# A change to a kernel

A Trainium2 kernel in Tile for eight cores. Each change is traced through the code before it is run; then its result is given, and at the end why.

## The inputs

From the reference program:

~~~python
kernel_name = 'mk_conv_preact_d2_conv_nhwc16_8150a6'
_drawn_inputs = setup_float32
def setup_float32(seed: int = 0):
    np.random.seed(seed)
    _w = jnp.asarray
    def _rec_inputs():
        import jax
        import jax.numpy as jnp
        _gk = jax.random.key(0)
        x = -7.109e-05 + 0.9999 * jax.random.normal(jax.random.fold_in(_gk, 1), (64, 256, 256, 16), jnp.float32)
        return x
    x = _rec_inputs()
    def _L0_conv_setup():
        import jax, jax.numpy as jnp
        import numpy as np
        from jax import lax
        N, H, W, C = (64, 256, 256, 16)
        O, K = (16, 3)
        key = jax.random.key(0)
        k_in, k_u, k_v, k_w = jax.random.split(key, 4)
        u = jax.random.normal(k_u, (O, K), dtype=jnp.float32) * np.sqrt(2.0 / (O + K)).astype(np.float32)
        v = jax.random.normal(k_v, (O, K), dtype=jnp.float32) * np.sqrt(2.0 / (O + K)).astype(np.float32)
        w = jax.random.normal(k_w, (O, C), dtype=jnp.float32) * np.sqrt(2.0 / (O + C)).astype(np.float32)
        b = jnp.zeros((O,), dtype=jnp.float32)
        inputs = jax.random.normal(k_in, (N, H, W, C), dtype=jnp.float32)
        return {'inputs': inputs, 'u': u, 'v': v, 'w': w, 'b': b}
    _L0_conv_all = _L0_conv_setup()
    _L0_conv_in = {k: v for k, v in _L0_conv_all.items() if k in ('u', 'v', 'w', 'b', )}
    del _L0_conv_all
    def _L1_conv_setup():
        import jax, jax.numpy as jnp
        import numpy as np
        from jax import lax
        N, H, W, C = (64, 256, 256, 16)
        O, K = (16, 3)
        key = jax.random.key(0)
        k_in, k_u, k_v, k_w = jax.random.split(key, 4)
        u = jax.random.normal(k_u, (O, K), dtype=jnp.float32) * np.sqrt(2.0 / (O + K)).astype(np.float32)
        v = jax.random.normal(k_v, (O, K), dtype=jnp.float32) * np.sqrt(2.0 / (O + K)).astype(np.float32)
        w = jax.random.normal(k_w, (O, C), dtype=jnp.float32) * np.sqrt(2.0 / (O + C)).astype(np.float32)
        b = jnp.zeros((O,), dtype=jnp.float32)
        inputs = jax.random.normal(k_in, (N, H, W, C), dtype=jnp.float32)
        return {'inputs': inputs, 'u': u, 'v': v, 'w': w, 'b': b}
    _L1_conv_all = _L1_conv_setup()
    _L1_conv_in = {k: v for k, v in _L1_conv_all.items() if k in ('u', 'v', 'w', 'b', )}
    del _L1_conv_all
    return {
        "x": x,
        "L0_conv_u": _L0_conv_in["u"],
        "L0_conv_v": _L0_conv_in["v"],
        "L0_conv_w": _L0_conv_in["w"],
        "L0_conv_b": _L0_conv_in["b"],
        "L1_conv_u": _L1_conv_in["u"],
        "L1_conv_v": _L1_conv_in["v"],
        "L1_conv_w": _L1_conv_in["w"],
        "L1_conv_b": _L1_conv_in["b"],
    }
def setup_float32(seed=0):
    import zlib
    import numpy as np
    out = dict(_drawn_inputs(seed))
    spreads = {'L0_conv_b': (0.0, 0.1), 'L1_conv_b': (0.0, 0.1)}
    factors = {}
    for name, (base, spread) in spreads.items():
        noise = np.random.default_rng([zlib.crc32(name.encode()), seed]).standard_normal(out[name].shape)
        drawn = base * np.exp(spread * noise) if base else spread * noise
        out[name] = jnp.asarray(drawn.astype(out[name].dtype))
    for name, factor in factors.items():
        out[name] = (out[name] * factor).astype(out[name].dtype)
    return out
def setup_inputs():
    return {k: jnp.asarray(v).astype(jnp.bfloat16) for k, v in setup_float32(0).items()}
~~~

## The kernel

This version passes the check below.

~~~python
import numpy as np
from concourse import mybir, bass
from concourse.libnrt import PhysicalAddress, get_dma_mask_from_physical, logical_to_physical_core_id
F32 = mybir.dt.float32
BF = mybir.dt.bfloat16
ALU = mybir.AluOpType
ACTF = mybir.ActivationFunctionType
POOL = mybir.EngineType.Pool
NIMG = 8
def input_shard_spec():
    return {"x": (("core_a", "core_b", "hbm"), None, None, None)}
def _tables():
    p = np.arange(128)
    r, wi, c = p // 64, (p // 16) % 4, p % 16
    mc = (c[:, None] == np.arange(16)[None]).astype(np.float32)
    wo = np.arange(6) - 1
    mu = np.zeros((128, 3, 6), np.float32)
    for j in range(3):
        mu[:, j, :] = (wi[:, None] - wo[None] + 1) == j
    mv = np.zeros((128, 3, 3), np.float32)
    for i in range(3):
        for ro in range(2):
            mv[:, i, ro] = (r - ro + 1) == i
        mv[:, i, 2] = np.where(r == 0, i == 2, i == 0)
    mg = np.zeros((128, 2, 32), np.float32)
    for g in range(8):
        mg[:, :, g * 4 : g * 4 + 4] = ((c // 2) == g)[:, None, None]
    ident = np.eye(128, dtype=np.float32)
    return np.concatenate([a.reshape(128, -1) for a in (mc, mu, mv, mg, ident)], axis=1)
def kernel(tc, ins, outs):
    nc = tc.nc
    x, out = ins["x"], outs[0]
    xv = x[:].rearrange("n (p r) w c -> n p r (w c)", r=2)
    ov = out[:].rearrange("n (p r) w c -> n p r (w c)", r=2)
    pid = nc.sync.partition_id()
    tab = _tables()
    tabd = nc.inline_tensor(tab, name="tables")
    groups = [list(range(8))]
    with (
        tc.sbuf_pool(name="const", bufs=1) as const,
        tc.sbuf_pool(name="xp", bufs=3) as xp,
        tc.sbuf_pool(name="op", bufs=5) as op,
        tc.sbuf_pool(name="sl", bufs=3) as slp,
        tc.sbuf_pool(name="sm", bufs=2) as sm,
        tc.psum_pool(name="ptp", bufs=3) as ptp,
        tc.psum_pool(name="pcv", bufs=2) as pcv,
        tc.psum_pool(name="pst", bufs=1) as pst,
    ):
        nc.scalar.preload_act_table(ACTF.Sqrt)
        X = {}
        def load(k):
            X[k] = xp.tile([128, 2, 4096], BF, name="ximg")
            for h in range(2):
                nc.scalar.dma_start(out=X[k][:, :, h * 2048 : (h + 1) * 2048], in_=xv[k, :, :, h * 2048 : (h + 1) * 2048])
        T = const.tile([128, tab.shape[1]], F32, name="T")
        nc.sync.dma_start(out=T[:], in_=tabd[:])
        load(0)
        us = const.tile([128, 2, 16, 3], BF, name="us")
        vs = const.tile([128, 2, 16, 3], BF, name="vs")
        ws = const.tile([128, 2, 16, 16], BF, name="ws")
        bs = const.tile([128, 2, 16], BF, name="bs")
        for L in range(2):
            for t, nm in ((us, "u"), (vs, "v"), (ws, "w")):
                src = ins[f"L{L}_conv_{nm}"][:, :].flatten().rearrange("(o f) -> o f", o=1)
                nc.sync.dma_start(out=t[:, L].rearrange("p a b -> p (a b)"), in_=src.broadcast_to([128, src.shape[1]]))
            src = ins[f"L{L}_conv_b"][:].rearrange("(o f) -> o f", o=1)
            nc.sync.dma_start(out=bs[:, L], in_=src.broadcast_to([128, 16]))
        o = 0
        mc = T[:, o : o + 16]
        o += 16
        mu = T[:, o : o + 18].rearrange("p (j w) -> p j w", j=3)
        o += 18
        mv = T[:, o : o + 9].rearrange("p (i r) -> p i r", i=3)
        o += 9
        mg = T[:, o : o + 64].rearrange("p (s g) -> p s g", s=2)
        o += 64
        ident = const.tile([128, 128], BF, name="ident")
        nc.vector.tensor_copy(out=ident[:], in_=T[:, o : o + 128])
        ones = const.tile([128, 128], BF, name="ones")
        nc.vector.memset(ones[:], 1.0 / 128)
        onesf = const.tile([128, 128], F32, name="onesf")
        nc.vector.memset(onesf[:], 1.0 / 512)
        epst = const.tile([128, 1], F32, name="epst")
        nc.vector.memset(epst[:], 1e-5)
        XTs = [const.tile([128, 64, 132], BF, name=f"xt{i}") for i in range(2)]
        for xt in XTs:
            nc.gpsimd.memset(xt[:, :, 1:2], 0.0)
            nc.gpsimd.memset(xt[:, :, 130:131], 0.0)
        Ws, brow = [], []
        for L in range(2):
            wm = sm.tile([128, 16, 16], F32, name="wm")
            nc.vector.tensor_tensor(out=wm[:], in0=ws[:, L], in1=mc.unsqueeze(1).broadcast_to([128, 16, 16]), op=ALU.mult)
            A = sm.tile([128, 16], F32, name="A")
            nc.vector.tensor_reduce(out=A[:], in_=wm[:], op=ALU.add, axis=mybir.AxisListType.X)
            U = sm.tile([128, 6, 16], F32, name="U")
            V = sm.tile([128, 3, 16], F32, name="V")
            for dst, m, src, n in ((U, mu, us, 6), (V, mv, vs, 3)):
                for j in range(3):
                    a = m[:, j, :].unsqueeze(2).broadcast_to([128, n, 16])
                    b = src[:, L, :, j].unsqueeze(1).broadcast_to([128, n, 16])
                    if j == 0:
                        nc.vector.tensor_tensor(out=dst[:], in0=a, in1=b, op=ALU.mult)
                    else:
                        t = sm.tile([128, 6, 16], F32, name="tmpw")
                        nc.vector.tensor_tensor(out=t[:, :n], in0=a, in1=b, op=ALU.mult)
                        nc.vector.tensor_tensor(out=dst[:], in0=dst[:], in1=t[:, :n], op=ALU.add)
            nc.vector.tensor_tensor(out=V[:], in0=V[:], in1=A[:].unsqueeze(1).broadcast_to([128, 3, 16]), op=ALU.mult)
            W = const.tile([128, 3, 6, 16], BF, name=f"W{L}")
            for rr in range(3):
                nc.vector.tensor_tensor(out=W[:, rr], in0=U[:], in1=V[:, rr].unsqueeze(1).broadcast_to([128, 6, 16]), op=ALU.mult)
            br = const.tile([128, 32, 16], BF, name=f"br{L}")
            nc.vector.tensor_copy(out=br[:], in_=bs[:, L].unsqueeze(1).broadcast_to([128, 32, 16]))
            Ws.append(W)
            brow.append(br)
        def stats(bn, xt, half):
            v = xt[:].rearrange("p r (w c) -> p r w c", c=16)
            for g in range(8):
                nc.vector.bn_stats(out=bn[:, g, half, :], in_=v[:, :, half * 128 : (half + 1) * 128, 2 * g : 2 * g + 2])
        def finish_stats(bn):
            t = bn[:].rearrange("p g h (e s) -> p (g h e) s", s=3)
            sq = sm.tile([128, 32], F32, name="sq")
            nc.vector.tensor_tensor(out=sq[:], in0=t[:, :, 1], in1=t[:, :, 1], op=ALU.mult)
            st = sm.tile([128, 2, 32], F32, name="st")
            nc.vector.tensor_copy(out=st[:, 0], in_=t[:, :, 1])
            nc.vector.scalar_tensor_tensor(out=st[:, 1], in0=t[:, :, 2], scalar=1.0 / 256, in1=sq[:], op0=ALU.mult, op1=ALU.add)
            ps = pst.tile([128, 2, 32], F32, name="pstat")
            nc.tensor.matmul(ps[:].rearrange("p a b -> p (a b)"), lhsT=onesf[:], rhs=st[:].rearrange("p a b -> p (a b)"), start=True, stop=True)
            pr = sm.tile([128, 2, 32], F32, name="pr")
            nc.vector.tensor_tensor(out=pr[:], in0=ps[:], in1=mg, op=ALU.mult)
            me = sm.tile([128, 2], F32, name="me")
            nc.vector.tensor_reduce(out=me[:], in_=pr[:], op=ALU.add, axis=mybir.AxisListType.X)
            var = sm.tile([128, 1], F32, name="var")
            nc.vector.scalar_tensor_tensor(out=var[:], in0=me[:, 0:1], scalar=me[:, 0:1], in1=me[:, 1:2], op0=ALU.mult, op1=ALU.subtract)
            nc.vector.tensor_scalar(out=var[:], in0=var[:], scalar1=-1.0, scalar2=0.0, op0=ALU.mult, op1=ALU.max)
            sd = sm.tile([128, 1], F32, name="sd")
            nc.scalar.activation(out=sd[:], in_=var[:], func=ACTF.Sqrt, bias=epst[:])
            rs = sm.tile([128, 1], F32, name="rs")
            nc.vector.reciprocal(out=rs[:], in_=sd[:])
            nb = sm.tile([128, 1], F32, name="nb")
            nc.vector.scalar_tensor_tensor(out=nb[:], in0=me[:, 0:1], scalar=-1.0, in1=rs[:], op0=ALU.mult, op1=ALU.mult)
            return rs, nb
        def transposes(xt, XT, rs, nb):
            for i in range(8):
                tp = ptp.tile([128, 8, 128], BF, name="tp")
                for b in range(8):
                    for r in range(2):
                        nc.tensor.transpose(out=tp[64 * r : 64 * r + 64, b], in_=xt[:, r, (8 * i + b) * 64 : (8 * i + b + 1) * 64], identity=ident[:])
                nc.scalar.activation(out=XT[:, 8 * i : 8 * i + 8, 2:130], in_=tp[:], func=ACTF.Identity, scale=rs[:], bias=nb[:])
        def conv(L, g, XT):
            ps = pcv.tile([128, 2, 512], F32, name="cps")
            W = Ws[L]
            for ro in range(2):
                nc.tensor.matmul(ps[:, ro], lhsT=ones[:], rhs=brow[L][:].rearrange("p a b -> p (a b)"), start=True, stop=False, skip_group_check=True)
            jobs = []
            for bi in range(-1, 9):
                b = 8 * g + bi
                if not 0 <= b < 64:
                    continue
                a, z = max(-1, -4 * bi), min(4, 31 - 4 * bi)
                jobs.append((b, (4 * bi + a) * 16, (4 * bi + z + 1) * 16, a + 1, z + 2))
            for b, c0, c1, a, z in jobs:
                for ro in range(2):
                    nc.tensor.matmul(ps[:, ro, c0:c1], lhsT=XT[:, b, 2:130], rhs=W[:, ro, a:z].rearrange("p a b -> p (a b)"), start=False, stop=False, skip_group_check=True)
            for n, (b, c0, c1, a, z) in enumerate(jobs):
                last = n == len(jobs) - 1
                nc.tensor.matmul(ps[:, 0, c0:c1], lhsT=XT[64:128, b, 1:129], rhs=W[64:128, 2, a:z].rearrange("p a b -> p (a b)"), start=False, stop=last, skip_group_check=True)
                nc.tensor.matmul(ps[:, 1, c0:c1], lhsT=XT[0:64, b, 3:131], rhs=W[0:64, 2, a:z].rearrange("p a b -> p (a b)"), start=False, stop=last, skip_group_check=True)
            return ps
        def gather(k, q, oc):
            slot = slp.tile([128, 7, 2, 1024], BF, name="slot")
            with tc.collective(replica_groups=groups, sems=1, shared_outs=[slot[:]], alternate_barrier_sems=True) as cc:
                for arm in tc.SwitchCoreId([POOL]):
                    rank = arm.logical % 8
                    base = arm.logical - rank
                    phys = [logical_to_physical_core_id(base + r, arm.node_id_4, trn_type="TRN2") for r in range(8)]
                    me = arm.pa.phys
                    if rank == 0:
                        cc.wait_entry_barrier(synchronizes=[slot[:]])
                        tot = sum(bin(get_dma_mask_from_physical(phys[r], me)).count("1") for r in range(1, 8))
                        cc.wait_inc(cc.sems[0], tot, acquire=[slot[:]])
                    else:
                        pa = PhysicalAddress.from_phys(phys[0], node_id=arm.node_id_4)
                        cc.remote_dma(
                            slot[:, rank - 1],
                            oc[:],
                            remote_sem=cc.sems[0],
                            pid=pa.pnc,
                            routing_id=pa.rid,
                            dma_engine_mask=get_dma_mask_from_physical(me, phys[0]),
                        )
            with tc.If(pid == 0):
                nc.sync.dma_start(out=ov[k, :, :, q * 1024 : (q + 1) * 1024], in_=oc[:])
                for r in range(1, 8):
                    nc.sync.dma_start(out=ov[r * NIMG + k, :, :, q * 1024 : (q + 1) * 1024], in_=slot[:, r - 1])
        bn0 = sm.tile([128, 8, 2, 6], F32, name="bn")
        for h in range(2):
            stats(bn0, X[0], h)
        for k in range(NIMG):
            if k + 1 < NIMG:
                load(k + 1)
            for L in range(2):
                XT = XTs[L]
                rs, nb = finish_stats(bn0)
                transposes(X[k], XT, rs, nb)
                if L == 0:
                    bn0 = sm.tile([128, 8, 2, 6], F32, name="bn")
                elif k + 1 < NIMG:
                    bn0 = sm.tile([128, 8, 2, 6], F32, name="bn")
                    for h in range(2):
                        stats(bn0, X[k + 1], h)
                for g in range(8):
                    ps = conv(L, g, XT)
                    sl = slice(g * 512, (g + 1) * 512)
                    if L == 0:
                        nc.vector.scalar_tensor_tensor(out=X[k][:, :, sl], in0=ps[:], scalar=0.0, in1=X[k][:, :, sl], op0=ALU.max, op1=ALU.add)
                        if g in (3, 7):
                            stats(bn0, X[k], g // 4)
                    else:
                        if g % 2 == 0:
                            oc = op.tile([128, 2, 1024], BF, name="oc")
                        nc.vector.scalar_tensor_tensor(out=oc[:, :, (g % 2) * 512 : (g % 2 + 1) * 512], in0=ps[:], scalar=0.0, in1=X[k][:, :, sl], op0=ALU.max, op1=ALU.add)
                        if g % 2 == 1:
                            gather(k, g // 2, oc)
~~~

## The check

Each version is built for the chip and then run in the instruction-level simulator with its race detector on. The run must end, and the outputs must be finite and agree with the reference within bounds. A version can fail by a data race, a semaphore race, a deadlock, NaN or inf, wrong values, a read of memory that it has not written, or a refusal by the build. The simulator fills memory that was never written with NaN and refuses most reads of bytes that still belong to an earlier tile. Tile gives a tile its slot at its first write; tiles of one tag take their slots in the order in which the code first writes them, while other ready work may be reordered; a deadlock over slots is found when the kernel is built.

## Change 1, to the kernel above

~~~diff
--- before.py
+++ after.py
@@ -1,3 +1,4 @@
+from contextlib import ExitStack
 import numpy as np
 from concourse import mybir, bass
 from concourse.libnrt import PhysicalAddress, get_dma_mask_from_physical, logical_to_physical_core_id
@@ -6,9 +7,9 @@
 ALU = mybir.AluOpType
 ACTF = mybir.ActivationFunctionType
 POOL = mybir.EngineType.Pool
-NIMG = 8
+PERIODS = 9
 def input_shard_spec():
-    return {"x": (("core_a", "core_b", "hbm"), None, None, None)}
+    return {}
 def _tables():
     p = np.arange(128)
     r, wi, c = p // 64, (p // 16) % 4, p % 16
@@ -30,41 +31,64 @@
 def kernel(tc, ins, outs):
     nc = tc.nc
     x, out = ins["x"], outs[0]
-    xv = x[:].rearrange("n (p r) w c -> n p r (w c)", r=2)
     ov = out[:].rearrange("n (p r) w c -> n p r (w c)", r=2)
     pid = nc.sync.partition_id()
     tab = _tables()
     tabd = nc.inline_tensor(tab, name="tables")
     groups = [list(range(8))]
+    def image(k, r):
+        if k < 4:
+            return 8 * k + r
+        if k < 8:
+            return 31 + 7 * (k - 4) + r if r else None
+        return {1: 61, 2: 62, 3: 63, 4: 60}.get(r)
+    def image_index(k):
+        if k < 4:
+            return pid + 8 * k
+        if k < 8:
+            return pid + (31 + 7 * (k - 4))
+        return (pid & 3) + 60
     with (
         tc.sbuf_pool(name="const", bufs=1) as const,
-        tc.sbuf_pool(name="xp", bufs=3) as xp,
-        tc.sbuf_pool(name="op", bufs=5) as op,
-        tc.sbuf_pool(name="sl", bufs=3) as slp,
+        tc.sbuf_pool(name="xp", bufs=1) as xp,
+        tc.sbuf_pool(name="op", bufs=4) as op,
         tc.sbuf_pool(name="sm", bufs=2) as sm,
-        tc.psum_pool(name="ptp", bufs=3) as ptp,
-        tc.psum_pool(name="pcv", bufs=2) as pcv,
-        tc.psum_pool(name="pst", bufs=1) as pst,
+        tc.psum_pool(name="ptp", bufs=2) as ptp,
+        tc.psum_pool(name="pcv", bufs=3) as pcv,
+        ExitStack() as late,
     ):
+        setup_pool = tc.sbuf_pool(name="setup", bufs=1)
+        su = setup_pool.__enter__()
         nc.scalar.preload_act_table(ACTF.Sqrt)
         X = {}
-        def load(k):
-            X[k] = xp.tile([128, 2, 4096], BF, name="ximg")
-            for h in range(2):
-                nc.scalar.dma_start(out=X[k][:, :, h * 2048 : (h + 1) * 2048], in_=xv[k, :, :, h * 2048 : (h + 1) * 2048])
-        T = const.tile([128, tab.shape[1]], F32, name="T")
-        nc.sync.dma_start(out=T[:], in_=tabd[:])
-        load(0)
-        us = const.tile([128, 2, 16, 3], BF, name="us")
-        vs = const.tile([128, 2, 16, 3], BF, name="vs")
-        ws = const.tile([128, 2, 16, 16], BF, name="ws")
-        bs = const.tile([128, 2, 16], BF, name="bs")
+        XB = [xp.tile([128, 2, 4096], BF, name=f"x{i}") for i in range(4)]
+        def load(k, parts):
+            X[k] = XB[k % 4]
+            src = x[bass.ds(image_index(k), 1)].rearrange("n (p r) w c -> (n p) r (w c)", r=2)
+            def go():
+                n = 4096 // parts
+                for h in range(parts):
+                    nc.sync.dma_start(out=X[k][:, :, h * n : (h + 1) * n], in_=src[:, :, h * n : (h + 1) * n])
+            if k < 4:
+                go()
+            else:
+                with tc.If(pid > 0):
+                    go()
+        load(0, 4)
+        T = su.tile([128, tab.shape[1]], F32, name="T")
+        nc.scalar.dma_start(out=T[:], in_=tabd[:])
+        us = su.tile([128, 2, 16, 3], BF, name="us")
+        vs = su.tile([128, 2, 16, 3], BF, name="vs")
+        ws = su.tile([128, 2, 16, 16], BF, name="ws")
+        bs = su.tile([128, 2, 16], BF, name="bs")
         for L in range(2):
             for t, nm in ((us, "u"), (vs, "v"), (ws, "w")):
                 src = ins[f"L{L}_conv_{nm}"][:, :].flatten().rearrange("(o f) -> o f", o=1)
-                nc.sync.dma_start(out=t[:, L].rearrange("p a b -> p (a b)"), in_=src.broadcast_to([128, src.shape[1]]))
+                nc.scalar.dma_start(out=t[:, L].rearrange("p a b -> p (a b)"), in_=src.broadcast_to([128, src.shape[1]]))
             src = ins[f"L{L}_conv_b"][:].rearrange("(o f) -> o f", o=1)
-            nc.sync.dma_start(out=bs[:, L], in_=src.broadcast_to([128, 16]))
+            nc.scalar.dma_start(out=bs[:, L], in_=src.broadcast_to([128, 16]))
+        for k in range(1, 4):
+            load(k, 2)
         o = 0
         mc = T[:, o : o + 16]
         o += 16
@@ -72,59 +96,77 @@
         o += 18
         mv = T[:, o : o + 9].rearrange("p (i r) -> p i r", i=3)
         o += 9
-        mg = T[:, o : o + 64].rearrange("p (s g) -> p s g", s=2)
+        mgt = const.tile([128, 2, 32], F32, name="mgt")
+        mg = mgt[:]
+        nc.gpsimd.tensor_copy(out=mg, in_=T[:, o : o + 64].rearrange("p (s g) -> p s g", s=2))
         o += 64
         ident = const.tile([128, 128], BF, name="ident")
-        nc.vector.tensor_copy(out=ident[:], in_=T[:, o : o + 128])
+        nc.gpsimd.tensor_copy(out=ident[:], in_=T[:, o : o + 128])
         ones = const.tile([128, 128], BF, name="ones")
-        nc.vector.memset(ones[:], 1.0 / 128)
+        nc.gpsimd.memset(ones[:], 1.0 / 128)
         onesf = const.tile([128, 128], F32, name="onesf")
-        nc.vector.memset(onesf[:], 1.0 / 512)
+        nc.gpsimd.memset(onesf[:], 1.0 / 512)
         epst = const.tile([128, 1], F32, name="epst")
-        nc.vector.memset(epst[:], 1e-5)
+        nc.gpsimd.memset(epst[:], 1e-5)
+        sts = [const.tile([128, 2, 8, 4], F32, name=f"st{i}") for i in range(2)]
+        for t in sts:
+            nc.gpsimd.memset(t[:], 0.0)
+        junk = const.tile([128, 2, 128, 2], BF, name="junk")
         XTs = [const.tile([128, 64, 132], BF, name=f"xt{i}") for i in range(2)]
         for xt in XTs:
             nc.gpsimd.memset(xt[:, :, 1:2], 0.0)
             nc.gpsimd.memset(xt[:, :, 130:131], 0.0)
         Ws, brow = [], []
         for L in range(2):
-            wm = sm.tile([128, 16, 16], F32, name="wm")
-            nc.vector.tensor_tensor(out=wm[:], in0=ws[:, L], in1=mc.unsqueeze(1).broadcast_to([128, 16, 16]), op=ALU.mult)
-            A = sm.tile([128, 16], F32, name="A")
+            wm = su.tile([128, 16, 16], F32, name="wm")
+            nc.gpsimd.tensor_tensor(out=wm[:], in0=ws[:, L], in1=mc.unsqueeze(1).broadcast_to([128, 16, 16]), op=ALU.mult)
+            A = su.tile([128, 16], F32, name="A")
             nc.vector.tensor_reduce(out=A[:], in_=wm[:], op=ALU.add, axis=mybir.AxisListType.X)
-            U = sm.tile([128, 6, 16], F32, name="U")
-            V = sm.tile([128, 3, 16], F32, name="V")
+            U = su.tile([128, 6, 16], F32, name="U")
+            V = su.tile([128, 3, 16], F32, name="V")
             for dst, m, src, n in ((U, mu, us, 6), (V, mv, vs, 3)):
                 for j in range(3):
                     a = m[:, j, :].unsqueeze(2).broadcast_to([128, n, 16])
                     b = src[:, L, :, j].unsqueeze(1).broadcast_to([128, n, 16])
                     if j == 0:
-                        nc.vector.tensor_tensor(out=dst[:], in0=a, in1=b, op=ALU.mult)
+                        nc.gpsimd.tensor_tensor(out=dst[:], in0=a, in1=b, op=ALU.mult)
                     else:
-                        t = sm.tile([128, 6, 16], F32, name="tmpw")
-                        nc.vector.tensor_tensor(out=t[:, :n], in0=a, in1=b, op=ALU.mult)
-                        nc.vector.tensor_tensor(out=dst[:], in0=dst[:], in1=t[:, :n], op=ALU.add)
-            nc.vector.tensor_tensor(out=V[:], in0=V[:], in1=A[:].unsqueeze(1).broadcast_to([128, 3, 16]), op=ALU.mult)
+                        t = su.tile([128, 6, 16], F32, name="tmpw")
+                        nc.gpsimd.tensor_tensor(out=t[:, :n], in0=a, in1=b, op=ALU.mult)
+                        nc.gpsimd.tensor_tensor(out=dst[:], in0=dst[:], in1=t[:, :n], op=ALU.add)
+            nc.gpsimd.tensor_tensor(out=V[:], in0=V[:], in1=A[:].unsqueeze(1).broadcast_to([128, 3, 16]), op=ALU.mult)
             W = const.tile([128, 3, 6, 16], BF, name=f"W{L}")
             for rr in range(3):
-                nc.vector.tensor_tensor(out=W[:, rr], in0=U[:], in1=V[:, rr].unsqueeze(1).broadcast_to([128, 6, 16]), op=ALU.mult)
+                nc.gpsimd.tensor_tensor(out=W[:, rr], in0=U[:], in1=V[:, rr].unsqueeze(1).broadcast_to([128, 6, 16]), op=ALU.mult)
             br = const.tile([128, 32, 16], BF, name=f"br{L}")
-            nc.vector.tensor_copy(out=br[:], in_=bs[:, L].unsqueeze(1).broadcast_to([128, 32, 16]))
+            nc.gpsimd.tensor_copy(out=br[:], in_=bs[:, L].unsqueeze(1).broadcast_to([128, 32, 16]))
             Ws.append(W)
             brow.append(br)
-        def stats(bn, xt, half):
+        setup_pool.__exit__(None, None, None)
+        slp = late.enter_context(tc.sbuf_pool(name="sl", bufs=3, reuse_waits="tile"))
+        NACT = 4
+        def stat_ops(bn, st, xt, half, nact):
             v = xt[:].rearrange("p r (w c) -> p r w c", c=16)
-            for g in range(8):
-                nc.vector.bn_stats(out=bn[:, g, half, :], in_=v[:, :, half * 128 : (half + 1) * 128, 2 * g : 2 * g + 2])
-        def finish_stats(bn):
-            t = bn[:].rearrange("p g h (e s) -> p (g h e) s", s=3)
+            def one(g):
+                src = v[:, :, half * 128 : (half + 1) * 128, 2 * g : 2 * g + 2]
+                if g < 8 - nact:
+                    nc.vector.bn_stats(out=bn[:, g, half, :], in_=src)
+                else:
+                    nc.scalar.activation(out=junk[:], in_=src, func=ACTF.Identity, scale=1.0 / 256, accum_out=st[:, 0, g, half : half + 1])
+                    nc.scalar.activation(out=junk[:], in_=src, func=ACTF.Square, scale=1.0 / 16, accum_out=st[:, 1, g, half : half + 1])
+            order = [g for p in zip(range(8 - nact), range(8 - nact, 8)) for g in p] if nact == 4 else list(range(8))
+            return [lambda g=g: one(g) for g in order]
+        def finish_stats(bn, st, nact):
+            n = 8 - nact
+            t = bn[:, :n].rearrange("p g h (e s) -> p (g h e) s", s=3)
+            s0 = st[:, 0, :n].rearrange("p g k -> p (g k)")
+            s1 = st[:, 1, :n].rearrange("p g k -> p (g k)")
+            nc.vector.tensor_copy(out=s0, in_=t[:, :, 1])
             sq = sm.tile([128, 32], F32, name="sq")
-            nc.vector.tensor_tensor(out=sq[:], in0=t[:, :, 1], in1=t[:, :, 1], op=ALU.mult)
-            st = sm.tile([128, 2, 32], F32, name="st")
-            nc.vector.tensor_copy(out=st[:, 0], in_=t[:, :, 1])
-            nc.vector.scalar_tensor_tensor(out=st[:, 1], in0=t[:, :, 2], scalar=1.0 / 256, in1=sq[:], op0=ALU.mult, op1=ALU.add)
-            ps = pst.tile([128, 2, 32], F32, name="pstat")
-            nc.tensor.matmul(ps[:].rearrange("p a b -> p (a b)"), lhsT=onesf[:], rhs=st[:].rearrange("p a b -> p (a b)"), start=True, stop=True)
+            nc.vector.tensor_tensor(out=sq[:, : 4 * n], in0=t[:, :, 1], in1=t[:, :, 1], op=ALU.mult)
+            nc.vector.scalar_tensor_tensor(out=s1, in0=t[:, :, 2], scalar=1.0 / 256, in1=sq[:, : 4 * n], op0=ALU.mult, op1=ALU.add)
+            ps = ptp.tile([128, 2, 32], F32, name="pstat", tag="tp")
+            nc.tensor.matmul(ps[:].rearrange("p a b -> p (a b)"), lhsT=onesf[:], rhs=st[:].rearrange("p a g b -> p (a g b)"), start=True, stop=True)
             pr = sm.tile([128, 2, 32], F32, name="pr")
             nc.vector.tensor_tensor(out=pr[:], in0=ps[:], in1=mg, op=ALU.mult)
             me = sm.tile([128, 2], F32, name="me")
@@ -139,13 +181,12 @@
             nb = sm.tile([128, 1], F32, name="nb")
             nc.vector.scalar_tensor_tensor(out=nb[:], in0=me[:, 0:1], scalar=-1.0, in1=rs[:], op0=ALU.mult, op1=ALU.mult)
             return rs, nb
-        def transposes(xt, XT, rs, nb):
-            for i in range(8):
-                tp = ptp.tile([128, 8, 128], BF, name="tp")
-                for b in range(8):
-                    for r in range(2):
-                        nc.tensor.transpose(out=tp[64 * r : 64 * r + 64, b], in_=xt[:, r, (8 * i + b) * 64 : (8 * i + b + 1) * 64], identity=ident[:])
-                nc.scalar.activation(out=XT[:, 8 * i : 8 * i + 8, 2:130], in_=tp[:], func=ACTF.Identity, scale=rs[:], bias=nb[:])
+        def transposes(i, xt, XT, rs, nb):
+            tp = ptp.tile([128, 8, 128], BF, name="tp")
+            for b in range(8):
+                for r in range(2):
+                    nc.tensor.transpose(out=tp[64 * r : 64 * r + 64, b], in_=xt[:, r, (8 * i + b) * 64 : (8 * i + b + 1) * 64], identity=ident[:])
+            nc.scalar.activation(out=XT[:, 8 * i : 8 * i + 8, 2:130], in_=tp[:], func=ACTF.Identity, scale=rs[:], bias=nb[:])
         def conv(L, g, XT):
             ps = pcv.tile([128, 2, 512], F32, name="cps")
             W = Ws[L]
@@ -167,6 +208,7 @@
                 nc.tensor.matmul(ps[:, 1, c0:c1], lhsT=XT[0:64, b, 3:131], rhs=W[0:64, 2, a:z].rearrange("p a b -> p (a b)"), start=False, stop=last, skip_group_check=True)
             return ps
         def gather(k, q, oc):
+            senders = [r for r in range(1, 8) if image(k, r) is not None]
             slot = slp.tile([128, 7, 2, 1024], BF, name="slot")
             with tc.collective(replica_groups=groups, sems=1, shared_outs=[slot[:]], alternate_barrier_sems=True) as cc:
                 for arm in tc.SwitchCoreId([POOL]):
@@ -174,11 +216,7 @@
                     base = arm.logical - rank
                     phys = [logical_to_physical_core_id(base + r, arm.node_id_4, trn_type="TRN2") for r in range(8)]
                     me = arm.pa.phys
-                    if rank == 0:
-                        cc.wait_entry_barrier(synchronizes=[slot[:]])
-                        tot = sum(bin(get_dma_mask_from_physical(phys[r], me)).count("1") for r in range(1, 8))
-                        cc.wait_inc(cc.sems[0], tot, acquire=[slot[:]])
-                    else:
+                    if rank in senders:
                         pa = PhysicalAddress.from_phys(phys[0], node_id=arm.node_id_4)
                         cc.remote_dma(
                             slot[:, rank - 1],
@@ -188,36 +226,67 @@
                             routing_id=pa.rid,
                             dma_engine_mask=get_dma_mask_from_physical(me, phys[0]),
                         )
+                    else:
+                        cc.wait_entry_barrier(synchronizes=[slot[:]])
+                        if rank == 0:
+                            tot = sum(bin(get_dma_mask_from_physical(phys[r], me)).count("1") for r in senders)
+                            cc.wait_inc(cc.sems[0], tot, acquire=[slot[:]])
             with tc.If(pid == 0):
-                nc.sync.dma_start(out=ov[k, :, :, q * 1024 : (q + 1) * 1024], in_=oc[:])
-                for r in range(1, 8):
-                    nc.sync.dma_start(out=ov[r * NIMG + k, :, :, q * 1024 : (q + 1) * 1024], in_=slot[:, r - 1])
-        bn0 = sm.tile([128, 8, 2, 6], F32, name="bn")
-        for h in range(2):
-            stats(bn0, X[0], h)
-        for k in range(NIMG):
-            if k + 1 < NIMG:
-                load(k + 1)
-            for L in range(2):
-                XT = XTs[L]
-                rs, nb = finish_stats(bn0)
-                transposes(X[k], XT, rs, nb)
+                if image(k, 0) is not None:
+                    nc.sync.dma_start(out=ov[image(k, 0), :, :, q * 1024 : (q + 1) * 1024], in_=oc[:])
+                for r in senders:
+                    nc.sync.dma_start(out=ov[image(k, r), :, :, q * 1024 : (q + 1) * 1024], in_=slot[:, r - 1])
+        BN = {}
+        def bnt(key):
+            BN[key] = sm.tile([128, 8, 2, 6], F32, name=f"bn{key[1]}")
+            return BN[key]
+        def layer(L, k):
+            XT = XTs[L]
+            nact = NACT if L == 0 else 0
+            norm = {}
+            oc = {}
+            def first():
+                norm["s"] = finish_stats(BN.pop((k, L)), sts[L], nact)
                 if L == 0:
-                    bn0 = sm.tile([128, 8, 2, 6], F32, name="bn")
-                elif k + 1 < NIMG:
-                    bn0 = sm.tile([128, 8, 2, 6], F32, name="bn")
-                    for h in range(2):
-                        stats(bn0, X[k + 1], h)
-                for g in range(8):
-                    ps = conv(L, g, XT)
-                    sl = slice(g * 512, (g + 1) * 512)
-                    if L == 0:
-                        nc.vector.scalar_tensor_tensor(out=X[k][:, :, sl], in0=ps[:], scalar=0.0, in1=X[k][:, :, sl], op0=ALU.max, op1=ALU.add)
-                        if g in (3, 7):
-                            stats(bn0, X[k], g // 4)
-                    else:
-                        if g % 2 == 0:
-                            oc = op.tile([128, 2, 1024], BF, name="oc")
-                        nc.vector.scalar_tensor_tensor(out=oc[:, :, (g % 2) * 512 : (g % 2 + 1) * 512], in0=ps[:], scalar=0.0, in1=X[k][:, :, sl], op0=ALU.max, op1=ALU.add)
-                        if g % 2 == 1:
-                            gather(k, g // 2, oc)
+                    bnt((k, 1))
+                transposes(0, X[k], XT, *norm["s"])
+            def step(g):
+                if g < 7:
+                    transposes(g + 1, X[k], XT, *norm["s"])
+                ps = conv(L, g, XT)
+                sl = slice(g * 512, (g + 1) * 512)
+                if L == 0:
+                    nc.vector.scalar_tensor_tensor(out=X[k][:, :, sl], in0=ps[:], scalar=0.0, in1=X[k][:, :, sl], op0=ALU.max, op1=ALU.add)
+                    if g in (3, 7):
+                        for f in stat_ops(BN[k, 1], sts[1], X[k], g // 4, 0):
+                            f()
+                else:
+                    if g % 2 == 0:
+                        oc["t"] = op.tile([128, 2, 1024], BF, name="oc")
+                    o = oc["t"]
+                    nc.vector.scalar_tensor_tensor(out=o[:, :, (g % 2) * 512 : (g % 2 + 1) * 512], in0=ps[:], scalar=0.0, in1=X[k][:, :, sl], op0=ALU.max, op1=ALU.add)
+                    if g % 2 == 1:
+                        gather(k, g // 2, o)
+            return [first] + [lambda g=g: step(g) for g in range(8)]
+        def stats0(k):
+            bnt((k, 0))
+            return stat_ops(BN[k, 0], sts[0], X[k], 0, NACT) + stat_ops(BN[k, 0], sts[0], X[k], 1, NACT)
+        for f in stats0(0):
+            f()
+        for f in layer(0, 0):
+            f()
+        for f in stats0(1):
+            f()
+        for k in range(PERIODS):
+            if 1 <= k and k + 3 < PERIODS:
+                load(k + 3, 2)
+            b = layer(1, k)
+            a = layer(0, k + 1) if k + 1 < PERIODS else []
+            s0 = stats0(k + 2) if k + 2 < PERIODS else []
+            for i in range(max(len(a), len(b) + 1)):
+                if i < len(a):
+                    a[i]()
+                if 1 <= i <= len(b):
+                    b[i - 1]()
+                for f in s0[2 * i : 2 * i + 2]:
+                    f()
~~~

### Trace

1. The hunks, in order.
- Header: `ExitStack`, `PERIODS = 9`, empty shard spec, so every core indexes all 64 images of `x`.
- `image` and `image_index`: a new map from (period, rank) to image.
- Pools: `xp` holds four named 16 KiB tiles, `op` goes 5 to 4, `ptp` 3 to 2, `pcv` 2 to 3, `pst` goes, `setup` is short-lived, and `sl` opens after it.
- Loads: moved to `nc.sync`, inside `tc.If(pid > 0)` for k >= 4. Parameters move to `nc.scalar`.
- Setup arithmetic moves to GpSimd; new `mgt`, `sts`, `junk`.
- Statistics: for L = 0, channel pairs 4..7 go to ScalarE with `accum_out`.
- `pstat` shares tag `tp`; transposes are interleaved with convolutions.
- `gather`: a sender list, and non-senders other than rank 0 only wait on the entry barrier.
- Main loop: layer 1 of image k runs beside layer 0 of k+1 and statistics of k+2.

2. Image map. k = 0..3 gives 8k+r, so 0..31. k = 4 gives 31+r for r = 1..7, so 32..38; k = 7 gives 53..59. k = 8 gives 61, 62, 63, 60 for ranks 1..4. All 64 appear once. `image_index(8)` is `(pid & 3) + 60`: ranks 1, 2, 3, 4 load 61, 62, 63, 60, which matches. Ranks 5..7 load 61..63 again and do not send. The largest index is 63. `"n (p r) w c -> (n p) r (w c)"` with n = 1 has partition step 8192 and 128 * 8192 equals one image, so the merge is legal. `pid` comes from `nc.sync` and the loads use it on that queue.

3. Does rank 0 read unwritten `x` tiles when the guarded load is skipped? `XB[0]` was written by load(0), and `XB[1..3]` by the unguarded k = 1..3 loads. Rank 0 therefore works at k = 4 on image 0 after its layer-0 update, which is finite. Each pass adds a ReLU of a normalised convolution, so it stays finite. `image(k, 0)` is None there and nothing of it is stored. No NaN follows.

4. Buffer reuse. load(4) is emitted at k = 1 into `XB[0]`; layer(1, 0), its last reader, was emitted at k = 0. load(8) comes at k = 5; layer(1, 4) came at k = 4. stats0(4) comes at k = 2, after load(4). Tile orders all of these through access history.

5. SBUF bytes per partition. `xp` 65536, `op` 16384, `sl` 3 * 28672 = 86016, `XTs` 33792. Const: `mgt` 256, `ident` 256, `ones` 256, `onesf` 512, `epst` 32, `sts` 512, `junk` 1024, W 1152, `br` 2048, together 6048. `sm`: `sq` 128, `pr` 256, five small tiles 160, bn0 and bn1 768, so 1312 * 2 = 2624. The total is 210400. The Trainium skill's SBUF page gives 224 KiB less 16 KiB of scratch, about 208 KiB. It fits by about 2,400. Setup is about 4.5 KiB and closes before `sl` opens, so the two do not add.

6. Do remote writes into `slot` hit setup bytes still in use on rank 0? `T`, `us`, `vs`, `ws`, `bs` are read by GpSimd work. `wm` is read by the DVE reduce, whose result `A` is read by the GpSimd multiply into V. So every setup access precedes the last GpSimd setup work. Tile must also release those tiles before giving the slot its address. The inside of `reuse_waits="tile"` is not printed, but the name asks for waits per reused tile, and nothing printed breaks the order.

7. PSUM. `tp` is 8 * 128 * 2 = 2048 B, one bank, two slots; `cps` is two banks, three slots; 2 + 6 = 8. `pstat` needs 256 B of a `tp` bank. Its matmul has `start=True`, and its reader `pr` precedes the transposes that need `rs`. Could two layers lock the two `tp` slots? Each tile is consumed by a reader that needs no later `tp` tile: `pr` for `pstat`, the activation for `tp`. For `cps`, the transposes of block g+1 come before `conv` g, so no cycle forms. The activation may wait on an earlier `conv` reading XT, and that `conv` is earlier in code.

8. Interleaving. `conv` g reads b from 8g-1 to 8g+8; blocks 0..g+1 are transposed by then, since step g calls `transposes(g + 1, ...)` first. At g = 7 no b = 64 exists. The in-place layer-0 update at step g touches columns 512g..512g+511, already transposed; block g+1 reads later columns. Statistics at g = 3 cover w 0..127, columns 0..2047, all updated. At g = 7 the second half is updated too.

9. Statistics scale. `bn_stats` sees 2 * 128 * 2 = 512 elements and returns even and odd means of 256; four columns per pair add to total/256. ScalarE sums x/256 over 512 elements in two columns, again total/256. `Square` with scale 1/16 gives x²/256, likewise equal. The zeroed columns 2 and 3 supply nothing, and no DVE write reaches g >= 4 in `sts[0]`. `onesf` at 1/512 then averages 128 * 4 entries as before. The order (a g b) matches `mg`, which has four columns per group. `bn[:, :4]` alone is read, and those pairs are written.

10. Does `sts[0]` for k+2 overwrite k+1 before its matmul? In trip i = 0, `a[0]()` emits `finish_stats` before the `s0[0:2]` writes, so the access history orders them. Before the loop, layer(0, 0) precedes stats0(1). `s0` has 16 entries, two per i, done at i = 7 of 10 trips. bn1 for k+1 is created at i = 0 but first written at i = 4, after `b[0]` reads bn1 of k at i = 1. Two slots suffice, for `rs` and `nb` as well: each layer holds one until its last transpose.

11. Engine legality. The GpSimd operands are all SBUF; PSUM is untouched. `accum_out` is F32 and [128, 1]; the output to `junk` has the input's shape [128, 2, 128, 2]. Square and Identity join Sqrt; the skill's ScalarE page says cheap functions fill every set, and a load is placed where one is needed. `junk` is never read.

12. Collective. Up to k = 7 ranks 1..7 send; rank 0 is the `else` arm, takes the barrier and waits for the summed mask counts. At k = 8 `senders` is [1, 2, 3, 4]; `tot` sums those four, and the stores read `slot[:, 0..3]` only. Ranks 5..7 still take `wait_entry_barrier`, so they too wait for the alternating barrier. Could they pass on without rank 0? They write nothing to it. The count equals the expected increments in each period. `op` at 4 slots only lengthens waits: an `oc` depends on its own gather, which needs no later `oc`.

13. SP order. On rank 0 the stores wait for peers; the peers' loads wait for their own readers and, through these, for the barrier. Rank 0 skips guarded loads, and no peer waits for one. No cycle appears.

14. No fault is found. The riskiest new access is the remote write into `slot` over the closed setup pool. The residual doubt is the unprinted pool option and the margin of about 2,400 bytes. The forecast is a pass.

Verdict before the run: it passes the check (chance of passing: 77 in 100).

### Result

The version passed the check.

## Why change 1 passed

A near version read memory that it had not written, or went out of bounds:

~~~text
concourse.bass_interp.WorkerFailure: Worker process crashed during simulation: 1 (exit code 1)
Worker 1 raised RuntimeError: Attempt to read data for sbuf tensor ximg_4217 (id: 79) accessed memory that's potentially conflicting with
- ximg_118 (line 65, id: 6)
~~~

From that version to this one:

~~~diff
--- before.py
+++ after.py
@@ -51,5 +51,5 @@
     with (
         tc.sbuf_pool(name="const", bufs=1) as const,
-        tc.sbuf_pool(name="xp", bufs=4) as xp,
+        tc.sbuf_pool(name="xp", bufs=1) as xp,
         tc.sbuf_pool(name="op", bufs=4) as op,
         tc.sbuf_pool(name="sm", bufs=2) as sm,
@@ -62,6 +62,7 @@
         nc.scalar.preload_act_table(ACTF.Sqrt)
         X = {}
+        XB = [xp.tile([128, 2, 4096], BF, name=f"x{i}") for i in range(4)]
         def load(k, parts):
-            X[k] = xp.tile([128, 2, 4096], BF, name="ximg")
+            X[k] = XB[k % 4]
             src = x[bass.ds(image_index(k), 1)].rearrange("n (p r) w c -> (n p) r (w c)", r=2)
             def go():
~~~

The easiest place to break is the guarded load. For k of 4 and more, `load` issues its DMA only under `with tc.If(pid > 0)`, so core 0 skips it, yet core 0 still runs `stats0(k)`, the transposes and both layers on `X[k]`.

What keeps that legal is `XB = [xp.tile([128, 2, 4096], BF, name=f"x{i}") for i in range(4)]` with `X[k] = XB[k % 4]`. Each buffer is one tile for the whole kernel. The unguarded loads for k = 0..3 write all four on every core, so core 0's later reads find its own older image: written, finite bytes of the same tile. `image(k, 0)` is None there, and no result of it is stored.

The near version took a new tile per period, `X[k] = xp.tile([128, 2, 4096], BF, name="ximg")`, from four rotating slots. From k = 4 a new tile took over an older tile's slot, and on the core that skips the load nothing had written it when `stats0(k)` came to read it. The message fits: a read of `ximg_4217` met bytes of `ximg_118`. Likely these are the fifth and the first image; the message gives no index. It names worker 1 without saying which core that worker runs, so that the reader is core 0 follows from the code, where only core 0 skips the load. The rule, that most reads of bytes that still belong to an earlier tile are refused, comes from the check's statement and the message.

On a chip. No chip run of this version is shown, and a pass in the simulator leaves that open.

The trace in hindsight. The forecast was right. Step 3 decided it: it asked what rank 0 reads when the load is skipped and closed on the unguarded loads into the fixed `XB` tiles, and those tiles are what separates the two versions. Step 14 ranks the slot over the setup pool as riskiest, but the near version's failure was in the image tiles.

Step 10 stands on recount: `a` and `b` have nine entries, so `max(9, 10)` gives 10 trips, and the 16 entries of `s0` end at i = 7. No number fails on recount: SBUF is 210400 of about 212,800.

Step 6 rested on the unprinted `reuse_waits="tile"`; the pass settles that for the simulator only.

Step 12 is false where it says that rank 0 "waits for the summed mask counts" in its arm. As called here, `cc.wait_inc` only declares the count that the semaphore will gain and itself holds no engine; core 0's later accesses to `slot`, here the stores after the join, wait for it. The conclusion that the counts match is not affected.

To carry over. When a load becomes conditional on the core while its readers stay unconditional, check that the skipping core reads a tile already written under that same tile, not a fresh tile from a rotating tag.
